# A change to a kernel

A Trainium2 kernel in raw Bass. Each change is traced through the code before it is run; then its result is given, and at the end why.

## The inputs

From the reference program:

~~~python
kernel_name = 'mk_flamingo_gated_d1_seqx_r4_3f2243'
~~~

The reference program's inputs, by name, type and shape:

~~~text
x: float32 [8, 112, 512]
ctx_2048: float32 [8, 375, 512]
g_xattn: float32 [1]
g_ffn: float32 [1]
L0_xattn_ln_w: float32 [512]
L0_xattn_ln_b: float32 [512]
L0_xattn_wq: float32 [2048, 512]
L0_xattn_wq_scale: float32 []
L0_xattn_q_in_scale: float32 [512]
L0_xattn_wqx: float32 [2048, 512]
L0_xattn_wqx_scale: float32 []
L0_xattn_qx_in_scale: float32 [512]
L0_xattn_wk: float32 [1024, 512]
L0_xattn_wk_scale: float32 []
L0_xattn_k_in_scale: float32 [512]
L0_xattn_wv: float32 [1024, 512]
L0_xattn_wv_scale: float32 []
L0_xattn_v_in_scale: float32 [512]
L0_xattn_w_kv_x: float32 [2048, 512]
L0_xattn_qln_w: float32 [128]
L0_xattn_qln_b: float32 [128]
L0_xattn_kln_w: float32 [128]
L0_xattn_kln_b: float32 [128]
L0_xattn_qxln_w: float32 [128]
L0_xattn_qxln_b: float32 [128]
L0_xattn_kxln_w: float32 [128]
L0_xattn_kxln_b: float32 [128]
L0_xattn_wproj: float32 [512, 4096]
L0_xattn_proj_w_scale: float32 []
L0_xattn_proj_in_scale: float32 []
L0_xattn_proj_smooth: float32 [4096]
L0_ffn_Wr: float32 [512, 8]
L0_ffn_Wg: float32 [8, 512, 512]
L0_ffn_Wu: float32 [8, 512, 512]
L0_ffn_Wd: float32 [8, 512, 512]
~~~

## The kernel

This version passes the check below. Parts that the changes do not touch are left out, as marked.

~~~python
from contextlib import ExitStack
import concourse.bass as bass
from concourse import mybir
F32 = mybir.dt.float32
F32R = mybir.dt.float32r
BF16 = mybir.dt.bfloat16
U16 = mybir.dt.uint16
U32 = mybir.dt.uint32
ALU = mybir.AluOpType
ACT = mybir.ActivationFunctionType
AX = mybir.AxisListType.X
P = 128
B, T, D = 8, 112, 512
TC, NC = 375, 3
CT = TC // NC
KB = D // P
NH, G, HD = 16, 8, 128
HPG = NH // G
GP = 4
HP = NH // GP
NT = B * T
EX, FF = 8, 512
FB = FF // P
# ... lines 24 to 29 stand in the diff
CQ, CQX, CK, CKX, CVX, CV = 0, 512, 1024, 1280, 1536, 1792
WC = 2048
LNC = 1536
V_LNW, V_LNB, V_SQ, V_SQX, V_SK, V_SV = 0, 4, 8, 12, 16, 20
V_QW, V_QB, V_KW, V_KB, V_QXW, V_QXB, V_KXW, V_KXB = range(24, 32)
NV = 32
S_WQ, S_WQX, S_WK, S_WV, S_PIN, S_PW, S_GX, S_GF = range(8)
# ... lines 37 to 42 stand in the diff
        def ps(ctx, name, shape, dt=F32):
            return ctx.enter_context(nc.psum_tensor(name, shape, dt))
        def sem(ctx, name):
            return ctx.enter_context(nc.semaphore(name))
        vec = sb(top, "vec", [P, NV])
        scal = sb(top, "scal", [P, 8])
        gate = sb(top, "gate", [P, 2])
        proj_scale = sb(top, "proj_scale", [P, 1])
# ... lines 51 to 56 stand in the diff
        with ExitStack() as c:
            xq = sb(c, "xq", [P, 4, KB, NT], BF16)
# ... lines 59 to 61 left out
            weights = CentredWeights(c, sb, sem, w_in, shared, wsc, wmul)
            with ExitStack() as c0:
                quantise_inputs(nc, c0, sb, ps, sem, x, vecs, scalars, smooth, vec, scal, gate,
# ... lines 65 to 82 stand in the diff
        self.raw = shared[:, :].rearrange("p (k n) -> p k n", k=KB)
        self.mean = sb(c, "w_mean", [P, KB, LNC // HD])
# ... lines 85 to 89 left out
    def fetch(self, sp, g, k):
        sp.dma_start(self.raw[:, k, :], self.w_in[g, :, k, :]).then_inc(self.in_done, 16)
    def means(self, v, g, k):
# ... lines 93 to 96 left out
        v.tensor_reduce(mean, self.raw[:, bass.ds(k, 1), 0:LNC].rearrange("p a (h d) -> p (a h) d", d=HD),
                        AX, ALU.add).then_inc(self.sum, 1)
        v.wait_ge(self.sum, 4 * g + k + 1)
        v.tensor_tensor(mean, mean, self.wmul[:, bass.ds(k, 1), :].rearrange("p a b -> p (a b)"),
                        ALU.mult).then_inc(self.mu, 1)
    def centre(self, act, g, k, part):
# ... lines 103 to 106 left out
        for h in range(4 * part, 4 * part + 4):
            cols = self.raw[:, block_k, h * HD:(h + 1) * HD].rearrange("p a b -> p (a b)")
# ... lines 109 to 112 left out
            else:
                act.activation(cols, cols, ACT.Identity, bias=mean)
        if part == 2:
            cols = self.raw[:, block_k, CV:WC].rearrange("p a b -> p (a b)")
            act.activation(cols, cols, ACT.Copy, scale=self.wsc[:, 3, block_k]).then_inc(self.cen, 1)
# ... lines 118 to 139 stand in the diff
    NORMS = []
    for j in range(TJ + LAG):
        if j < TJ:
            NORMS.append((0, j))
# ... lines 144 to 147 left out
    xs = sb(c, "xs", [P, TJ, D])
# ... lines 149 to 161 left out
    const_done = sem(c, "const_done")
    pool_self = sem(c, "pool_self")
# ... lines 164 to 174 left out
    y_done = sem(c, "y_done")
# ... lines 176 to 189 left out
    def _(pool):
# ... lines 191 to 194 left out
        pool.affine_select(out=ident[:, :], in_=ident[:, :], compare_op=ALU.not_equal, fill=1.0,
                           base=0, pattern=[[-1, P]], channel_multiplier=1).then_inc(const_done, 1)
# ... lines 197 to 203 left out
    def _(act):
# ... lines 205 to 219 left out
        for n in range(4):
            if n >= 2:
                act.wait_ge(round_done, n - 1)
            for k in range(KB):
                last = act.activation(yq[:, n % 2, k, :], hT[:, k, :], ACT.Copy, scale=inv[:, n, k:k + 1])
# ... lines 225 to 243 left out
    def _(v):
        count = [0]
        def link(ins):
            count[0] += 1
            ins.then_inc(dve, 1)
            v.wait_ge(dve, count[0])
# ... lines 250 to 267 left out
        for n in range(4):
            last = v.tensor_scalar(wsc[:, n, :], vec[:, V_SQ + 4 * n:V_SQ + 4 * n + 4],
                                   scal[:, S_WQ + n:S_WQ + n + 1], None, ALU.mult)
        link(last)
        for n, (lo, hi) in enumerate(((0, 4), (4, 8), (8, 10))):
            last = v.tensor_scalar(wmul[:, :, lo:hi], wsc[:, n, :].unsqueeze(2).to_broadcast([P, KB, hi - lo]),
                                   -1.0 / HD, None, ALU.mult)
        v.memset(wmul[:, :, 10:12], -1.0 / HD)
        for col in (V_KW, V_KB, V_KXW, V_KXB):
            last = v.tensor_scalar(vec[:, col:col + 1], vec[:, col:col + 1], SCALE, None, ALU.mult)
# ... lines 278 to 283 left out
        for n in range(4):
            v.wait_ge(y_done, n + 1)
            round_fp8(v, link, flat(xq[:, n, :, :]), flat(yq[:, n % 2, :, :]), flat(ye[:, :, :]),
                      flat(ysum[:, :, :])).then_inc(round_done, 1)
def flat(ap):
    return ap.rearrange("p a b -> p (a b)")
def round_fp8(v, link, out, y, e, total):
    link(v.tensor_scalar(y, y, FP8_MAX, -FP8_MAX, ALU.min, ALU.max))
    link(v.tensor_scalar(e.bitcast(U16), y.bitcast(U16), 0x7F80, None, ALU.bitwise_and))
    link(v.tensor_scalar(e, e, 2.0 ** -6, 1.5 * 2.0 ** 4, ALU.max, ALU.mult))
    link(v.tensor_tensor(total, y, e, ALU.add))
    return v.tensor_tensor(out, total, e, ALU.subtract)
# ... lines 296 to 302 stand in the diff
    smg = sb(c, "smg", [P, 8])
    c_raw = sb(c, "c_raw", [P, NC, KB, CT])
# ... lines 305 to 358 left out
    ex_done = sem(c, "ex_done")
# ... lines 360 to 386 left out
    def _(sp):
        def load_w(gp):
            for k in range(KB):
                sp.wait_ge(wl_done[k], gp + 1)
                sp.wait_ge(wh_done, 4 * gp + k + 1)
                weights.fetch(sp, gp, k)
# ... lines 393 to 396 left out
        def store(st):
            sp.wait_ge(ct_done, st + 1)
            sp.dma_start(catd[st], cat[:, :]).then_inc(cat_out, 16)
        sp.sem_inc(cat_out, 16)
        for gp in range(GP):
            s0 = gp * B
            for b in range(2):
                for k in range(NC):
# ... lines 405 to 410 stand in the diff
                for k in range(KB):
                    sp.wait_ge(wl_done[k], GP + 1)
                    sp.wait_ge(wh_done, 4 * GP + k + 1)
                for n in range(4):
                    sp.dma_start(shared[:, n * D:(n + 1) * D], wproj[0, n]).then_inc(wp_load[n], 16)
                sp.wait_ge(cat_out, 16 * (B + 1))
                sp.dma_start(cat_tile(shared), catd[0:B].rearrange("b p n -> p b n")
                             ).then_inc(cat_load[0], 16)
            with sp.Fori(2, B) as b:
                for k in range(NC):
                    load_c(s0 + b, b, k)
                store(s0 + b - 2)
        store(GP * B - 2)
        store(GP * B - 1)
# ... lines 425 to 430 stand in the diff
        pool.sem_inc(rs_done, 6)
        def rstd(s, j):
            rows, lo, hi = STAT[j]
            pool.wait_ge(rd_done, 6 * (s + 1) + j + 1)
            pool.tensor_tensor(va[0:rows, lo:hi], ss[0:rows, lo:hi], epst[0:rows, lo:hi],
                               ALU.add).then_inc(va_done, 1)
# ... lines 437 to 440 left out
        def c_low(s, k):
            pool.wait_ge(ch_done, 3 * (s + 1) + k + 1)
            pool.wait_ge(pj_rdy, 6 * s + 4 + k)
            pool.tensor_tensor(flat(c_lo[:, k, :, :]), flat(c_raw[:, k, :, :]),
                               flat(c_hi[:, k, :, :]).bitcast(F32), ALU.subtract).then_inc(cl_done, 1)
        def w_low(g, k):
            pool.wait_ge(wh_done, 4 * (g + 1) + k + 1)
            pool.tensor_tensor(w_lo[:, k, :], w_raw[:, k, :], w_hi[:, k, :].bitcast(F32),
                               ALU.subtract).then_inc(wl_done[k], 1)
# ... lines 450 to 463 left out
    def _(act):
# ... lines 465 to 478 left out
        def take(s, j, par):
            bank = p_proj[:, j % 2, :]
            act.wait_ge(pj_rdy, 6 * (s + 1) + j + 1)
            act.wait_ge(tr_rdy, 10 * s + (j + 1 if j < 3 else 5))
            if j < 2:
                act.activation((nq, nqx)[j][0:T, :], bank[0:T, :], ACT.Copy)
                n, rows = 512, T
            elif j == 2:
                act.wait_ge(ou_rdy, 2 * s)
                act.activation(nk[0:T, :], bank[0:T, 0:256], ACT.Copy)
                act.activation(val[0:T, par, :], bank[0:T, 256:512], ACT.Copy)
                n, rows = 256, T
            else:
                act.activation(nkx[0:CT, j - 3, :], bank[0:CT, 0:256], ACT.Copy)
                act.activation(valx[0:CT, par, j - 3, :], bank[0:CT, 256:512], ACT.Copy)
                n, rows = 256, CT
            act.wait_ge(rd_done, 6 * (s + 1) + j - 1)
            act.activation(sq[0:rows, j % 2, 0:n], bank[0:rows, 0:n], ACT.Square,
                           scale=float(HD) ** -0.5).then_inc(pj_done, 1)
        def turned(t, n):
# ... lines 499 to 503 left out
            dst = (qT[:, :], qxT[:, :], kT[:, :], kxT[:, 0, :], kxT[:, 1, :])[n]
# ... lines 505 to 507 left out
        def exp_self(t):
# ... lines 509 to 511 left out
            for h in range(HP):
                last = act.activation(pself[0:T, h, :], p_self[0:T, h * T:(h + 1) * T], ACT.Exp,
# ... lines 514 to 675 left out
    def _(v):
# ... lines 677 to 695 left out
        def inputs(s, b):
            v.wait_ge(pj_rdy, 6 * s + 3)
            for n in range(4):
                last = v.tensor_copy(xqs[:, n, :, :], xq[:, n, :, bass.ds(b * T, T)])
            last.then_inc(xqs_done, 1)
        def sums(s, j):
            rows, lo, hi = STAT[j]
# ... lines 703 to 707 left out
        def scale(s, j):
            rows, lo, hi = STAT[j]
# ... lines 710 to 825 left out
        with v.Fori(0, 3) as i:
            s = s0 + 2 * i
            step(s + 1, 2 * i + 2, s, None, False, None)
            step(s + 2, 2 * i + 3, s + 1, None, False, None)
        step(s0 + 7, None, s0 + 6, None, False, None)
# ... lines 831 to 838 stand in the diff
    w_lo = sb(c, "p_lo", [P, 2, D], F32R)
# ... lines 840 to 846 stand in the diff
    shift = sb(c, "shift", [P, TJ])
    acc = ps(c, "p_acc", [P, TJ, D])
# ... lines 849 to 854 left out
    x1_done = sem(c, "x1_done")
# ... lines 856 to 858 left out
    rstd_pow = sem(c, "rstd_pow")
    rstd_done = sem(c, "rstd_done1")
# ... lines 861 to 867 stand in the diff
    def _(sp):
        def load_cat(i, r):
            sp.dma_start(cat[r], catd[(2 * i + r) * B:(2 * i + r + 1) * B].rearrange("b p n -> p b n")
                         ).then_inc(cat_load[r], 16)
        def load_w(i, n):
            sp.wait_ge(hi_done, N * (i + 1) + n - 3)
            sp.wait_ge(lo_done, N * (i + 1) + n - 3)
            sp.dma_start(w_raw[:, n % 4, :], wproj[2 * i + n // NB, n % NB]).then_inc(w_load[n % 4], 16)
        load_cat(0, 1)
# ... lines 877 to 884 stand in the diff
                load_cat(1, n // NB)
            load_w(1, n)
            if n == NB:
                for m in range(3):
                    ffn.fetch(sp, W, 0, m)
    @block.gpsimd
    def _(pool):
        for j in range(TJ):
            one = slice(j, j + 1)
            pool.wait_ge(stat_done, j + 1)
            pool.tensor_tensor(rstd[:, one], mv[:, j, 1:2], mhalf[:, 0:1], ALU.pow).then_inc(rstd_pow, 1)
            pool.wait_ge(rstd_pow, j + 1)
            pool.tensor_tensor(shift[:, one], mv[:, j, 0:1], rstd[:, one], ALU.mult).then_inc(rstd_done, 1)
# ... lines 898 to 905 stand in the diff
                act.wait_ge(mm_done, N * (i + 1) + n - 1)
                act.activation(w_hi[:, n % 2, :], w_raw[:, n % 4, :], ACT.Copy).then_inc(hi_done, 1)
        ffn.high(act, 0, 0)
        ffn.high(act, 0, 1)
        for j in range(TJ):
            act.wait_ge(rstd_done, j + 1)
            act.activation(xs[:, j, :], x1[:, j, :], ACT.Identity, bias=shift[:, j:j + 1],
                           scale=rstd[:, j:j + 1]).then_inc(norm_done, 1)
        for n in range(2 * KB):
            k, (lo, hi) = n % KB, GROUP[n // KB]
# ... lines 916 to 922 stand in the diff
        def ready(i, n):
            pe.wait_ge(hi_done, N * (i + 1) + n + 1)
            pe.wait_ge(lo_done, N * (i + 1) + n + 1)
            pe.wait_ge(cr_done, N * (i + 1) + n + 1)
        def block_of(n, j, first=False, last=False):
# ... lines 928 to 939 left out
        for j in range(TJ):
            block_of(N - 2, j)
            block_of(N - 1, j, last=True).then_inc(acc_done, 1)
        pe.wait_ge(x1_done, 2)
        for n in range(2 * KB):
# ... lines 945 to 951 stand in the diff
            t.then_inc(tr_done, 1)
    @block.vector
# ... lines 954 to 961 stand in the diff
                v.wait_ge(cat_load[r], 16 * (i + 1))
# ... lines 963 to 966 left out
                v.tensor_tensor(w_lo[:, n % 2, :], w_raw[:, n % 4, :], w_hi[:, n % 2, :].bitcast(F32),
                                ALU.subtract).then_inc(lo_done, 1)
        ffn.low(v, 0, 0)
        ffn.low(v, 0, 1)
        v.wait_ge(x_in, 16)
        for j in range(TJ + 2):
# ... lines 973 to 979 stand in the diff
            if j >= 2:
                v.wait_ge(bn_done, j - 1)
                v.bn_aggr(mv[:, j - 2, :], st[:, j - 2, :]).then_inc(ag_done, 1)
# ... lines 983 to 1146 stand in the diff
            ins.then_inc(dve, 1)
            v.wait_ge(dve, count[0])
        def route():
            v.wait_ge(lg_rdy, 1)
            lp = p_lg[:, 0:TJ * EX].rearrange("p (b e) -> p b e", e=EX)
            link(v.tensor_reduce(m1[:, :], lp, AX, ALU.max))
            v.tensor_tensor(lg[:, :, :], lp, m1[:, :].unsqueeze(2).to_broadcast([P, TJ, EX]),
                            ALU.subtract).then_inc(lg_cen, 1)
            v.wait_ge(ex_done, 1)
            link(v.tensor_reduce(m1[:, :], pr[:, :, :], AX, ALU.add))
            link(v.reciprocal(m1[:, :], m1[:, :]))
            link(v.tensor_tensor(pr[:, :, :], pr[:, :, :], m1[:, :].unsqueeze(2).to_broadcast([P, TJ, EX]),
                                 ALU.mult))
            for j in range(TJ):
                last = v.max(top[:, j, :], pr[:, j, :])
            link(last)
            for j in range(TJ):
# ... lines 1164 to 1208 stand in the diff
    from concourse.bass_utils import run_bass_kernel_spmd
    a = {k: np.asarray(v) for k, v in inputs.items()}
    L = "L0_xattn_"
# ... lines 1212 to 1224 left out
    order = (1, 2, 0, 3)
    wproj = a[L + "wproj"].T.reshape(2, GP, 2, HPG, P, D).transpose(*order, 4, 5).reshape(GP, 8, P, D)
# ... lines 1227 to 1235 left out
    for name, v in arrays.items():
        v = np.ascontiguousarray(v)
        feed[f"in_{name}"] = v
        args.append(nc.dram_tensor(f"in_{name}", v.shape, mybir.dt.from_np(v.dtype), kind="ExternalInput").ap())
# ... lines 1240 to 1243 left out
~~~

## The check

Each version is built for the chip and then run in the instruction-level simulator with its race detector on. The run must end, and the outputs must be finite and agree with the reference within bounds. A version can fail by a data race, a semaphore race, a deadlock, NaN or inf, wrong values, a read of memory that it has not written, or a refusal by the build. The simulator fills memory that was never written with NaN and refuses most reads of bytes that still belong to an earlier tile.

## Change 1, to the kernel above

~~~diff
--- before.py
+++ after.py
@@ -24,6 +24,8 @@
 HALF = NT // 2
 TJ = NT // P
 GROUP = ((0, 4), (4, TJ))
+TI = 2 * TJ + EX - 1
+SLOTS = EX * NT + P
 EPS = 1e-5
 SCALE = float(HD) ** -0.5
 FP8_MAX = 448.0
@@ -37,6 +39,8 @@
 def transformer_block(nc, x, ctxT, vecs, scalars, smooth, w_in, wproj, Wr, Wg, Wu, Wd, out):
     catd = nc.dram_tensor("cat_scratch", (GP * B, P, 8 * T), BF16)
     cat_w = catd.ap() if hasattr(catd, "ap") else catd
+    rows_in = nc.dram_tensor("rows_in", (SLOTS, D), F32).ap()
+    rows_out = nc.dram_tensor("rows_out", (SLOTS, D), F32).ap()
     with ExitStack() as top:
         def sb(ctx, name, shape, dt=F32):
             return ctx.enter_context(nc.sbuf_tensor(name, shape, dt))
@@ -51,6 +55,9 @@
         ident = sb(top, "ident", [P, P])
         mhalf = sb(top, "mhalf", [P, 16])
         epst = sb(top, "epst", [P, 16])
+        zero = sb(top, "zero", [P, D])
+        zero_done = sem(top, "zero_done")
+        cleared = sem(top, "cleared")
         shared = sb(top, "shared", [P, KB * WC])
         wp_load = [sem(top, f"wp_load{r}") for r in range(4)]
         cat_load = [sem(top, f"cat_load{r}") for r in range(2)]
@@ -65,18 +72,18 @@
                                 proj_scale, ident, mhalf, epst, xq, smi, weights)
             with ExitStack() as c1:
                 attention(nc, c1, sb, ps, sem, ctxT, wproj, cat_w, vec, ident, mhalf, epst, xq, smi,
-                          weights, shared, wp_load, cat_load)
+                          weights, shared, wp_load, cat_load, rows_in, zero, zero_done, cleared)
         with ExitStack() as c:
             x1 = sb(c, "x1", [P, TJ, D])
-            xT = sb(c, "xT", [P, KB, NT])
-            xhi = sb(c, "xhi", [P, KB, NT], F32R)
-            xlo = sb(c, "xlo", [P, KB, NT], F32R)
+            wr = sb(c, "wr", [P, KB, EX])
+            wr_in = sem(c, "wr_in")
             ffn = SplitWeights(c, sb, sem)
             with ExitStack() as c2:
-                projection(nc, c2, sb, ps, sem, x, wproj, cat_w, (Wg, Wu, Wd), ident, mhalf,
-                           proj_scale, x1, xT, xhi, xlo, shared, wp_load, cat_load, ffn)
+                projection(nc, c2, sb, ps, sem, x, wproj, cat_w, (Wg, Wu, Wd), Wr, ident, mhalf,
+                           proj_scale, x1, wr, wr_in, shared, wp_load, cat_load, ffn)
             with ExitStack() as c3:
-                experts(nc, c3, sb, ps, sem, Wr, (Wg, Wu, Wd), gate, x1, xT, xhi, xlo, ffn, out)
+                experts(nc, c3, sb, ps, sem, (Wg, Wu, Wd), gate, ident, x1, wr, wr_in, shared, ffn,
+                        rows_in, rows_out, cleared, out)
 class CentredWeights:
     def __init__(self, c, sb, sem, w_in, shared, wsc, wmul):
         self.w_in, self.wsc, self.wmul = w_in, wsc, wmul
@@ -118,22 +125,30 @@
 class SplitWeights:
     def __init__(self, c, sb, sem):
         self.raw = [sb(c, f"raw_{n}", [P, KB, FF]) for n in "gud"]
-        self.hi = [sb(c, f"hi_{n}", [P, KB, FF], F32R) for n in "gud"]
-        self.lo = [sb(c, f"lo_{n}", [P, KB, FF], F32R) for n in "gud"]
+        self.hi = [[sb(c, f"hi_{n}0", [P, KB, FF], F32R)] for n in "gud"]
+        self.lo = [[sb(c, f"lo_{n}0", [P, KB, FF], F32R)] for n in "gud"]
         self.load = [sem(c, f"load_{n}") for n in "gud"]
         self.h_done = [sem(c, f"hi_done_{n}") for n in "gud"]
         self.l_done = [sem(c, f"lo_done_{n}") for n in "gud"]
+    def second_slot(self, c, sb):
+        for n, name in enumerate("gud"):
+            self.hi[n].append(sb(c, f"hi_{name}1", [P, KB, FF], F32R))
+            self.lo[n].append(sb(c, f"lo_{name}1", [P, KB, FF], F32R))
     def fetch(self, sp, W, e, n):
-        sp.dma_start(self.raw[n][:, :, :], W[n][e].rearrange("(k p) f -> p k f", p=P)
-                     ).then_inc(self.load[n], 16)
-    def high(self, act, e, n):
-        act.wait_ge(self.load[n], 16 * (e + 1))
-        act.activation(flat(self.hi[n][:, :, :]), flat(self.raw[n][:, :, :]), ACT.Copy
+        which = W[n][e] if isinstance(e, int) else W[n][bass.ds(e, 1)].rearrange("a k f -> (a k) f")
+        sp.dma_start(self.raw[n][:, :, :], which.rearrange("(k p) f -> p k f", p=P)).then_inc(self.load[n], 16)
+    def high(self, act, i, n):
+        act.wait_ge(self.load[n], 16 * (i + 1))
+        act.activation(flat(self.hi[n][i % 2][:, :, :]), flat(self.raw[n][:, :, :]), ACT.Copy
                        ).then_inc(self.h_done[n], 1)
-    def low(self, v, e, n):
-        v.wait_ge(self.h_done[n], e + 2)
-        v.tensor_tensor(flat(self.lo[n][:, :, :]), flat(self.raw[n][:, :, :]),
-                        flat(self.hi[n][:, :, :]).bitcast(F32), ALU.subtract).then_inc(self.l_done[n], 1)
+    def low(self, eng, i, n):
+        eng.wait_ge(self.h_done[n], i + 1)
+        eng.tensor_tensor(flat(self.lo[n][i % 2][:, :, :]), flat(self.raw[n][:, :, :]),
+                          flat(self.hi[n][i % 2][:, :, :]).bitcast(F32), ALU.subtract).then_inc(self.l_done[n], 1)
+def normed_rows(shared):
+    return shared[:, KB * WC - TJ * D:].rearrange("p (j d) -> p j d", j=TJ)
+def normed_channels(shared):
+    return shared[:, 0:KB * NT].rearrange("p (k n) -> p k n", k=KB)
 def quantise_inputs(nc, c, sb, ps, sem, x, vecs, scalars, smooth, vec, scal, gate, proj_scale,
                     ident, mhalf, epst, xq, smi, weights):
     LAG = 3
@@ -296,7 +311,7 @@
 def cat_tile(shared):
     return shared[:, 4 * D:4 * D + B * 4 * T].bitcast(BF16).rearrange("p (b n) -> p b n", b=B)
 def attention(nc, c, sb, ps, sem, ctxT, wproj, catd, vec, ident, mhalf, epst, xq, smi,
-              weights, shared, wp_load, cat_load):
+              weights, shared, wp_load, cat_load, rows_in, zero, zero_done, cleared):
     w_raw, w_cen = weights.raw, weights.cen
     w_hi = sb(c, "w_hi", [P, KB, WC], F32R)
     w_lo = sb(c, "w_lo", [P, KB, WC], F32R)
@@ -405,6 +420,12 @@
                     load_c(s0 + b, b, k)
                 if gp > 0:
                     store(s0 + b - 2)
+            if gp == 0:
+                sp.wait_ge(zero_done, 1)
+                for e in range(EX):
+                    sp.dma_start(rows_in[e * NT:(e + 1) * NT, :].rearrange("(j p) d -> p j d", p=P),
+                                 zero[:, :].unsqueeze(1).to_broadcast([P, TJ, D])).then_inc(cleared, 16)
+                sp.dma_start(rows_in[EX * NT:SLOTS, :], zero[:, :]).then_inc(cleared, 16)
             if gp + 1 < GP:
                 load_w(gp + 1)
             else:
@@ -425,6 +446,7 @@
         sp.wait_ge(cat_out, 16 * (GP * B + 1))
     @block.gpsimd
     def _(pool):
+        pool.memset(zero[:, :], 0.0).then_inc(zero_done, 1)
         pool.sem_inc(cl_done, 3)
         pool.sem_inc(wl_done[KB - 1], 1)
         pool.sem_inc(va_done, 6)
@@ -831,8 +853,8 @@
         step(None, None, s0 + 7, None, False, None)
 STAT = ((T, 0, 4), (T, 4, 8), (T, 8, 10), (CT, 10, 12), (CT, 12, 14), (CT, 14, 16))
 TURNED = (HP * T, HP * T, 2 * T, TC, TC)
-def projection(nc, c, sb, ps, sem, x, wproj, catd, W, ident, mhalf, proj_scale,
-               x1, xT, xhi, xlo, shared, w_load, cat_load, ffn):
+def projection(nc, c, sb, ps, sem, x, wproj, catd, W, Wr, ident, mhalf, proj_scale,
+               x1, wr, wr_in, shared, w_load, cat_load, ffn):
     NB = 8
     w_raw = shared[:, 0:4 * D].rearrange("p (r d) -> p r d", r=4)
     w_hi = sb(c, "p_hi", [P, 2, D], F32R)
@@ -840,7 +862,8 @@
     odd = sb(c, "p_cat", [P, B, NB * T], BF16)
     cat = (cat_tile(shared), odd[:, :, :])
     catr = sb(c, "p_catr", [P, 2, NT], F32R)
-    xs = sb(c, "xs1", [P, TJ, D])
+    xs = normed_rows(shared)
+    xT = normed_channels(shared)
     st = sb(c, "st1", [P, TJ, 6])
     mv = sb(c, "mv1", [P, TJ, 2])
     rstd = sb(c, "rstd1", [P, TJ])
@@ -861,7 +884,6 @@
     norm_done = sem(c, "norm_done1")
     tr_done = sem(c, "tr_done1")
     xT_done = sem(c, "xT_done")
-    xh_done = sem(c, "xh_done")
     block = c.enter_context(nc.Block())
     N = 2 * NB
     @block.sync
@@ -877,8 +899,9 @@
         for n in range(4, N):
             load_w(0, n)
             if n == 7:
-                sp.dma_start(xs[:, :, :], x.rearrange("b t d -> (b t) d").rearrange("(j p) d -> p j d", p=P)
+                sp.dma_start(x1[:, :, :], x.rearrange("b t d -> (b t) d").rearrange("(j p) d -> p j d", p=P)
                              ).then_inc(x_in, 16)
+                sp.dma_start(wr[:, :, :], Wr.rearrange("(k p) e -> p k e", p=P)).then_inc(wr_in, 16)
         for n in range(N):
             if n % NB == 0:
                 sp.wait_ge(cr_done, N + NB * (n // NB + 1))
@@ -898,8 +921,6 @@
     @block.scalar
     def _(act):
         act.sem_inc(hi_done, N)
-        for n in range(3):
-            act.sem_inc(ffn.h_done[n], 1)
         with act.Fori(0, GP // 2) as i:
             for n in range(N):
                 act.wait_ge(w_load[n % 4], 64 * i + 16 * (n // 4 + 1))
@@ -916,7 +937,6 @@
             cols = slice(lo * P, hi * P)
             act.wait_ge(tr_done, n + 1)
             act.activation(xT[:, k, cols], acc[:, n % 2, 0:(hi - lo) * P], ACT.Copy).then_inc(xT_done, 1)
-            act.activation(xhi[:, k, cols], acc[:, n % 2, 0:(hi - lo) * P], ACT.Copy).then_inc(xh_done, 1)
     @block.tensor
     def _(pe):
         pe.sem_inc(mm_done, N)
@@ -945,7 +965,7 @@
             k, (lo, hi) = n % KB, GROUP[n // KB]
             pe.wait_ge(norm_done, hi)
             if n >= 2:
-                pe.wait_ge(xh_done, n - 1)
+                pe.wait_ge(xT_done, n - 1)
             for j in range(lo, hi):
                 t = pe.transpose(acc[:, n % 2, (j - lo) * P:(j - lo + 1) * P], xs[:, j, k * P:(k + 1) * P],
                                  ident[:, :])
@@ -954,8 +974,6 @@
     def _(v):
         v.sem_inc(lo_done, N)
         v.sem_inc(cr_done, N)
-        for n in range(3):
-            v.sem_inc(ffn.l_done[n], 1)
         with v.Fori(0, GP // 2) as i:
             for n in range(N):
                 r, j = n // NB, n % NB
@@ -973,7 +991,7 @@
             if j < TJ:
                 v.wait_ge(acc_done, j + 1)
                 v.scalar_tensor_tensor(out=x1[:, j, :], in0=acc[:, j, :], scalar=proj_scale[:, 0:1],
-                                       in1=xs[:, j, :], op0=ALU.mult, op1=ALU.add).then_inc(x1_done, 1)
+                                       in1=x1[:, j, :], op0=ALU.mult, op1=ALU.add).then_inc(x1_done, 1)
             if 1 <= j <= TJ:
                 v.wait_ge(x1_done, j)
                 v.bn_stats(st[:, j - 1, :], x1[:, j - 1, :]).then_inc(bn_done, 1)
@@ -983,164 +1001,280 @@
                 v.wait_ge(ag_done, j - 1)
                 v.tensor_scalar(mv[:, j - 2, 0:1], mv[:, j - 2, 0:1], -1.0, None, ALU.mult)
                 v.tensor_scalar(mv[:, j - 2, 1:2], mv[:, j - 2, 1:2], EPS, None, ALU.add).then_inc(stat_done, 1)
-        for n in range(2 * KB):
-            k, (lo, hi) = n % KB, GROUP[n // KB]
-            cols = slice(lo * P, hi * P)
-            v.wait_ge(xh_done, n + 1)
-            v.tensor_tensor(xlo[:, k, cols], xT[:, k, cols], xhi[:, k, cols].bitcast(F32), ALU.subtract)
-def experts(nc, c, sb, ps, sem, Wr, W, gate, x1, xT, xhi, xlo, ffn, out):
+def experts(nc, c, sb, ps, sem, W, gate, ident, x1, wr, wr_in, shared, ffn, rows_in, rows_out, cleared, out):
+    ffn.second_slot(c, sb)
     hi, lo, h_done, l_done = ffn.hi, ffn.lo, ffn.h_done, ffn.l_done
-    sg = sb(c, "sg", [P, 2, HALF])
-    hf = sb(c, "hf", [P, 2, HALF])
-    hhi = sb(c, "hhi", [P, FB, NT], F32R)
-    hlo = sb(c, "hlo", [P, FB, NT], F32R)
-    ce = sb(c, "ce", [P, TJ])
-    coef = sb(c, "coef", [P, TJ, EX])
-    wr = sb(c, "wr", [P, KB, EX])
+    xs, xT = normed_rows(shared), normed_channels(shared)
+    back = shared[:, 0:2 * TJ * D].rearrange("p (n d) -> p n d", n=2 * TJ)
     lg = sb(c, "lg", [P, TJ, EX])
     pr = sb(c, "pr", [P, TJ, EX])
     m1 = sb(c, "m1", [P, TJ])
     top = sb(c, "top", [P, TJ, EX])
     idx = sb(c, "idx", [P, TJ, EX], U32)
     idf = sb(c, "idf", [P, TJ, EX])
-    iota = sb(c, "iota", [P, EX])
-    sel = sb(c, "sel", [P, TJ, EX])
-    pg = ps(c, "pg", [P, 2, 512])
-    pu = ps(c, "pu", [P, 2, 512])
-    pd = ps(c, "pd", [P, 2, 512])
+    one_hot = sb(c, "one_hot", [P, 2, TJ, EX])
+    chosen = sb(c, "chosen", [P, TJ, EX], BF16)
+    place = sb(c, "place", [P, TJ, EX])
+    picked = sb(c, "picked", [P, 2, TJ, EX])
+    slot_f = sb(c, "slot_f", [P, 2, TJ])
+    slot = sb(c, "slot", [P, 2, TJ], U32)
+    full = sb(c, "full", [P, EX, TJ])
+    n_tiles = sb(c, "n_tiles", [P, EX])
+    upto = sb(c, "upto", [P, EX, EX])
+    end = sb(c, "end", [P, EX])
+    past = sb(c, "past", [P, TI, EX])
+    before = sb(c, "before", [P, TI, EX])
+    of_tile = sb(c, "of_tile", [P, 2, TI])
+    tab = sb(c, "tab", [P, 2, TI], U32)
+    expert_no = sb(c, "expert_no", [P, EX])
+    expert_row = sb(c, "expert_row", [P, EX])
+    tile_no = sb(c, "tile_no", [P, TI])
+    tile_row = sb(c, "tile_row", [P, TI])
+    block_row = sb(c, "block_row", [P, TJ])
+    le = sb(c, "le", [P, EX, EX])
+    tri = sb(c, "tri", [P, P])
+    tri_bf = sb(c, "tri_bf", [P, P], BF16)
+    ones_bf = sb(c, "ones_bf", [P, P], BF16)
+    xr = sb(c, "xr", [P, 2, D])
+    xh = sb(c, "xh", [P, 2, KB, P], F32R)
+    xl = sb(c, "xl", [P, 2, KB, P], F32R)
+    sg = sb(c, "sg", [P, FF])
+    hf = sb(c, "hf", [P, FF])
+    hh = sb(c, "hh", [P, FB, P], F32R)
+    hl = sb(c, "hl", [P, FB, P], F32R)
+    y = sb(c, "y", [P, 2, D])
+    pg = ps(c, "pg", [P, 512])
+    pu = ps(c, "pu", [P, 512])
+    pd = ps(c, "pd", [P, 512])
+    p_x = ps(c, "p_x", [P, 512])
+    p_h = ps(c, "p_h", [P, 512])
     p_lg = ps(c, "p_lg", [P, 512])
-    gu_rdy = sem(c, "gu_rdy")
+    p_rank = ps(c, "p_rank", [P, 512])
+    p_count = ps(c, "p_count", [P, 512])
+    const_done = sem(c, "const_done2")
+    pool_self = sem(c, "pool_self2")
+    lg_rdy = sem(c, "lg_rdy")
+    lg_cen = sem(c, "lg_cen")
+    ex_done = sem(c, "lg_exp")
+    chosen_done = sem(c, "chosen_done")
+    rank_rdy = sem(c, "rank_rdy")
+    slot_done = sem(c, "slot_done")
+    tab_done = sem(c, "tab_done")
+    scattered = sem(c, "scattered")
+    dve = sem(c, "dve_chain2")
+    xr_in = [sem(c, f"xr_in{r}") for r in range(2)]
+    tx_rdy = sem(c, "tx_rdy")
+    xh_done = sem(c, "xh_done")
+    xl_done = sem(c, "xl_done")
+    g_rdy = sem(c, "g_rdy")
+    u_rdy = sem(c, "u_rdy")
     sg_done = sem(c, "sg_done")
-    hm_done = sem(c, "hm_done")
+    hf_done = sem(c, "hf_done")
+    th_rdy = sem(c, "th_rdy")
     hh_done = sem(c, "hh_done")
     hl_done = sem(c, "hl_done")
     dn_rdy = sem(c, "dn_rdy")
-    ac_done = sem(c, "ac_done")
-    ce_done = sem(c, "ce_done")
+    y_done = sem(c, "y_done2")
+    y_out = [sem(c, f"y_out{r}") for r in range(2)]
+    fetched = [sem(c, f"fetched{n}") for n in range(2 * TJ)]
+    x2_done = sem(c, "x2_done")
     stored = sem(c, "stored")
-    wr_in = sem(c, "wr_in")
-    iota_done = sem(c, "iota_done")
-    lg_rdy = sem(c, "lg_rdy")
-    lg_cen = sem(c, "lg_cen")
-    ex_done = sem(c, "lg_exp")
-    dve = sem(c, "dve_chain2")
     block = c.enter_context(nc.Block())
     tokens = out.rearrange("b t d -> (b t) d")
     @block.sync
     def _(sp):
-        sp.dma_start(wr[:, :, :], Wr.rearrange("(k p) e -> p k e", p=P)).then_inc(wr_in, 16)
-        with sp.Fori(1, EX) as e:
-            for n in range(3):
-                sp.wait_ge(h_done[n], e + 1)
-                sp.wait_ge(l_done[n], e + 1)
-                ffn.fetch(sp, W, e, n)
+        sp.wait_ge(tab_done, 1)
+        def expert_of(i):
+            return sp.value_load(tab[0:1, 1, i:i + 1], min_val=0, max_val=EX - 1)
+        def row_of(i):
+            return sp.value_load(tab[0:1, 0, i:i + 1], min_val=0, max_val=EX * NT)
+        def load_rows(i, row):
+            if i >= 2:
+                sp.wait_ge(tx_rdy, i - 1)
+            sp.dma_start(xr[:, i % 2, :], rows_in[bass.ds(row, P), :]).then_inc(xr_in[i % 2], 16)
+        def load_w(i, n, e):
+            sp.wait_ge(h_done[n], i)
+            sp.wait_ge(l_done[n], i)
+            ffn.fetch(sp, W, e, n)
+        def store(i, row):
+            sp.wait_ge(y_done, i + 1)
+            sp.dma_start(rows_out[bass.ds(row, P), :], y[:, i % 2, :]).then_inc(y_out[i % 2], 16)
+        e = expert_of(1)
+        load_w(1, 0, e)
+        load_w(1, 1, e)
+        rows = {0: row_of(0), 1: row_of(1)}
+        sp.wait_ge(scattered, 16 * 2 * TJ)
+        load_rows(0, rows[0])
+        load_rows(1, rows[1])
+        for i in range(TI):
+            if i + 1 < TI:
+                load_w(i + 1, 2, e)
+            if i + 2 < TI:
+                e = expert_of(i + 2)
+                load_w(i + 2, 0, e)
+                rows[i + 2] = row_of(i + 2)
+                load_rows(i + 2, rows[i + 2])
+                load_w(i + 2, 1, e)
+            if i >= 1:
+                store(i - 1, rows.pop(i - 1))
+        store(TI - 1, rows.pop(TI - 1))
         for j in range(TJ):
-            sp.wait_ge(ac_done, TJ * EX + j + 1)
+            sp.wait_ge(x2_done, 2 * j + 2)
             sp.dma_start(tokens[j * P:(j + 1) * P, :], x1[:, j, :]).then_inc(stored, 16)
         sp.wait_ge(stored, 16 * TJ)
     @block.gpsimd
     def _(pool):
-        pool.iota(iota[:, :], pattern=[[1, EX]], base=0, channel_multiplier=0,
-                  allow_small_or_imprecise_dtypes=True).then_inc(iota_done, 1)
+        pool.iota(expert_no[:, :], pattern=[[1, EX]], base=0, channel_multiplier=0,
+                  allow_small_or_imprecise_dtypes=True).then_inc(pool_self, 1)
+        pool.iota(expert_row[:, :], pattern=[[NT, EX]], base=0, channel_multiplier=0,
+                  allow_small_or_imprecise_dtypes=True).then_inc(pool_self, 1)
+        pool.iota(tile_no[:, :], pattern=[[1, TI]], base=0, channel_multiplier=0,
+                  allow_small_or_imprecise_dtypes=True).then_inc(pool_self, 1)
+        pool.iota(tile_row[:, :], pattern=[[P, TI]], base=0, channel_multiplier=0,
+                  allow_small_or_imprecise_dtypes=True).then_inc(pool_self, 1)
+        pool.iota(block_row[:, :], pattern=[[P, TJ]], base=0, channel_multiplier=0,
+                  allow_small_or_imprecise_dtypes=True).then_inc(pool_self, 1)
+        pool.memset(le[:, :, :], 1.0).then_inc(pool_self, 1)
+        pool.memset(tri[:, :], 1.0).then_inc(pool_self, 1)
+        pool.memset(ones_bf[:, :], 1.0).then_inc(pool_self, 1)
+        pool.wait_ge(pool_self, 8)
+        pool.affine_select(out=le[:, :, :], in_=le[:, :, :], compare_op=ALU.is_ge, fill=0.0, base=0,
+                           pattern=[[1, EX], [-1, EX]], channel_multiplier=0).then_inc(pool_self, 1)
+        pool.affine_select(out=tri[:, :], in_=tri[:, :], compare_op=ALU.is_gt, fill=0.0, base=0,
+                           pattern=[[1, P]], channel_multiplier=-1).then_inc(pool_self, 1)
+        pool.wait_ge(pool_self, 10)
+        pool.tensor_copy(tri_bf[:, :], tri[:, :]).then_inc(const_done, 1)
+        pool.wait_ge(cleared, 16 * (EX + 1))
+        pool.wait_ge(slot_done, 1)
+        for j in range(TJ):
+            for r in range(2):
+                pool.indirect_dma_start(
+                    out=rows_in[:, :], out_offset=bass.IndirectOffsetOnAxis(ap=slot[:, r, j:j + 1], axis=0),
+                    in_=xs[:, j, :], in_offset=None).then_inc(scattered, 16)
+        for i in range(1, TI):
+            if i >= 2:
+                pool.wait_ge(u_rdy, i - 1)
+            ffn.low(pool, i, 1)
+        for r in range(2):
+            pool.wait_ge(y_out[r], 16 * ((TI + 1 - r) // 2))
+        for j in range(TJ):
+            for r in range(2):
+                pool.indirect_dma_start(
+                    out=back[:, 2 * j + r, :], out_offset=None, in_=rows_out[:, :],
+                    in_offset=bass.IndirectOffsetOnAxis(ap=slot[:, r, j:j + 1], axis=0)
+                ).then_inc(fetched[2 * j + r], 16)
     @block.scalar
     def _(act):
-        act.sem_inc(sg_done, 8)
-        act.sem_inc(hh_done, 8)
-        def split(e, n):
-            if n < 2:
-                act.wait_ge(gu_rdy, 8 * e + 8)
-            else:
-                act.wait_ge(dn_rdy, TJ * e + TJ)
-            ffn.high(act, e, n)
-        def silu(e, m):
-            act.wait_ge(gu_rdy, 8 * (e + 1) + m + 1)
-            act.wait_ge(hm_done, 8 * (e + 1) + m - 1)
-            act.activation(sg[:, m % 2, :], pg[:, m % 2, 0:HALF], ACT.Silu).then_inc(sg_done, 1)
-        def high(e, m):
-            act.wait_ge(hm_done, 8 * (e + 1) + m + 1)
-            act.wait_ge(dn_rdy, TJ * e + TJ)
-            act.activation(hhi[:, m % FB, m // FB * HALF:(m // FB + 1) * HALF], hf[:, m % 2, :],
-                           ACT.Copy).then_inc(hh_done, 1)
-        def expert(e, first=False, last=False):
-            silu(e, 0)
-            split(e, 2)
-            for m in range(1, 8):
-                high(e, m - 1)
-                silu(e, m)
-            high(e, 7)
-            if first:
-                act.wait_ge(lg_cen, 1)
-                act.activation(pr[:, :, :], lg[:, :, :], ACT.Exp).then_inc(ex_done, 1)
-            if not last:
-                split(e + 1, 0)
-                split(e + 1, 1)
-        expert(0, first=True)
-        with act.Fori(1, EX - 1) as e:
-            expert(e)
-        expert(EX - 1, last=True)
+        act.wait_ge(lg_cen, 1)
+        act.activation(pr[:, :, :], lg[:, :, :], ACT.Exp).then_inc(ex_done, 1)
+        def rows_high(i):
+            act.wait_ge(tx_rdy, i + 1)
+            if i >= 2:
+                act.wait_ge(u_rdy, i - 1)
+            act.activation(flat(xh[:, i % 2, :, :]), p_x[:, :], ACT.Copy).then_inc(xh_done, 1)
+        def inner_high(i):
+            act.wait_ge(th_rdy, i + 1)
+            if i >= 1:
+                act.wait_ge(dn_rdy, i)
+            act.activation(flat(hh[:, :, :]), p_h[:, :], ACT.Copy).then_inc(hh_done, 1)
+        def take(i):
+            act.wait_ge(dn_rdy, i + 1)
+            if i >= 2:
+                act.wait_ge(y_out[i % 2], 16 * (i // 2))
+            act.activation(y[:, i % 2, :], pd[:, :], ACT.Copy).then_inc(y_done, 1)
+        rows_high(0)
+        for i in range(TI):
+            if i >= 1:
+                inner_high(i - 1)
+            if i >= 2:
+                act.wait_ge(dn_rdy, i - 1)
+            ffn.high(act, i, 2)
+            act.wait_ge(g_rdy, i + 1)
+            if i >= 1:
+                act.wait_ge(hf_done, i)
+            act.activation(sg[:, :], pg[:, :], ACT.Silu).then_inc(sg_done, 1)
+            if i + 1 < TI:
+                if i >= 1:
+                    act.wait_ge(g_rdy, i)
+                ffn.high(act, i + 1, 0)
+                rows_high(i + 1)
+                if i >= 1:
+                    act.wait_ge(u_rdy, i)
+                ffn.high(act, i + 1, 1)
+            if i >= 1:
+                take(i - 1)
+        inner_high(TI - 1)
+        take(TI - 1)
     @block.tensor
     def _(pe):
-        pe.sem_inc(gu_rdy, 8)
-        pe.sem_inc(dn_rdy, TJ)
-        def expert(e, first=False):
-            for m in range(8):
-                f, h = m % FB, m // FB
-                if m == 0:
-                    for n in range(2):
-                        pe.wait_ge(h_done[n], e + 2)
-                        pe.wait_ge(l_done[n], e + 2)
-                pe.wait_ge(hm_done, 8 * (e + 1) + m - 1)
-                for n, bank in ((0, pg), (1, pu)):
-                    for i in range(3 * KB):
-                        k = i // 3
-                        w, a = ((hi, xhi), (hi, xlo), (lo, xhi))[i % 3]
-                        mm = pe.matmul(bank[:, m % 2, 0:HALF], w[n][:, k, f * P:(f + 1) * P],
-                                       a[:, k, h * HALF:(h + 1) * HALF], start=(i == 0), stop=(i == 3 * KB - 1))
-                mm.then_inc(gu_rdy, 1)
-            if first:
-                pe.wait_ge(wr_in, 16)
-                for j in range(TJ):
-                    for k in range(KB):
-                        mm = pe.matmul(p_lg[:, j * EX:(j + 1) * EX], xT[:, k, j * P:(j + 1) * P], wr[:, k, :],
-                                       start=(k == 0), stop=(k == KB - 1))
-                mm.then_inc(lg_rdy, 1)
-            pe.wait_ge(h_done[2], e + 2)
-            pe.wait_ge(l_done[2], e + 2)
-            for j in range(TJ):
-                if j == 0:
-                    pe.wait_ge(hl_done, 8 * (e + 1) + FB)
-                elif (j + 1) * P > HALF >= j * P:
-                    pe.wait_ge(hl_done, 8 * (e + 1) + 2 * FB)
-                pe.wait_ge(ac_done, TJ * (e + 1) + j - 1)
-                for i in range(3 * FB):
-                    k = i // 3
-                    a, w = ((hhi, hi), (hhi, lo), (hlo, hi))[i % 3]
-                    mm = pe.matmul(pd[:, j % 2, :], a[:, k, j * P:(j + 1) * P], w[2][:, k, :],
-                                   start=(i == 0), stop=(i == 3 * FB - 1))
-                mm.then_inc(dn_rdy, 1)
-        expert(0, first=True)
-        with pe.Fori(1, EX) as e:
-            expert(e)
+        pe.wait_ge(wr_in, 16)
+        for j in range(TJ):
+            for k in range(KB):
+                mm = pe.matmul(p_lg[:, j * EX:(j + 1) * EX], xT[:, k, j * P:(j + 1) * P], wr[:, k, :],
+                               start=(k == 0), stop=(k == KB - 1))
+        mm.then_inc(lg_rdy, 1)
+        pe.wait_ge(const_done, 1)
+        pe.wait_ge(chosen_done, 1)
+        for j in range(TJ):
+            pe.matmul(p_count[:, 0:EX], ones_bf[:, :], chosen[:, j, :], start=(j == 0), stop=(j == TJ - 1))
+        ranks = p_rank[:, 0:TJ * EX].rearrange("p (j e) -> p j e", e=EX)
+        pe.matmul(p_rank[:, 0:TJ * EX], tri_bf[:, :], flat(chosen[:, :, :]), start=True, stop=False,
+                  skip_group_check=True)
+        for j in range(TJ - 1):
+            mm = pe.matmul(ranks[:, j + 1:TJ, :], ones_bf[:, :],
+                           chosen[:, j, :].unsqueeze(1).to_broadcast([P, TJ - 1 - j, EX]),
+                           start=False, stop=(j == TJ - 2), skip_group_check=True)
+        mm.then_inc(rank_rdy, 1)
+        def turn_rows(i):
+            pe.wait_ge(xr_in[i % 2], 16 * (i // 2 + 1))
+            if i >= 1:
+                pe.wait_ge(xl_done, i)
+            for k in range(KB):
+                mm = pe.transpose(p_x[:, k * P:(k + 1) * P], xr[:, i % 2, k * P:(k + 1) * P], ident[:, :])
+            mm.then_inc(tx_rdy, 1)
+        def up(i, n):
+            bank, done = ((pg, g_rdy), (pu, u_rdy))[n]
+            pe.wait_ge(h_done[n], i + 1)
+            pe.wait_ge(l_done[n], i + 1)
+            if i >= 1:
+                pe.wait_ge((sg_done, hf_done)[n], i)
+            for m in range(3 * KB):
+                k = m // 3
+                a, w = ((xh, hi), (xh, lo), (xl, hi))[m % 3]
+                mm = pe.matmul(bank[:, :], a[:, i % 2, k, :], w[n][i % 2][:, k, :],
+                               start=(m == 0), stop=(m == 3 * KB - 1))
+            mm.then_inc(done, 1)
+        def down(i):
+            pe.wait_ge(h_done[2], i + 1)
+            pe.wait_ge(l_done[2], i + 1)
+            pe.wait_ge(hl_done, i + 1)
+            if i >= 1:
+                pe.wait_ge(y_done, i)
+            for m in range(3 * FB):
+                k = m // 3
+                a, w = ((hh, hi), (hh, lo), (hl, hi))[m % 3]
+                mm = pe.matmul(pd[:, :], a[:, k, :], w[2][i % 2][:, k, :],
+                               start=(m == 0), stop=(m == 3 * FB - 1))
+            mm.then_inc(dn_rdy, 1)
+        turn_rows(0)
+        for i in range(TI):
+            pe.wait_ge(xh_done, i + 1)
+            pe.wait_ge(xl_done, i + 1)
+            up(i, 0)
+            up(i, 1)
+            if i + 1 < TI:
+                turn_rows(i + 1)
+            if i >= 1:
+                down(i - 1)
+            pe.wait_ge(hf_done, i + 1)
+            if i >= 1:
+                pe.wait_ge(hl_done, i)
+            for k in range(FB):
+                mm = pe.transpose(p_h[:, k * P:(k + 1) * P], hf[:, k * P:(k + 1) * P], ident[:, :])
+            mm.then_inc(th_rdy, 1)
+        down(TI - 1)
     @block.vector
     def _(v):
-        v.sem_inc(hm_done, 8)
-        v.sem_inc(hl_done, 8)
-        v.sem_inc(ac_done, TJ)
-        def product(e, m):
-            v.wait_ge(sg_done, 8 * (e + 1) + m + 1)
-            v.wait_ge(hh_done, 8 * (e + 1) + m - 1)
-            v.tensor_tensor(hf[:, m % 2, :], sg[:, m % 2, :], pu[:, m % 2, 0:HALF], ALU.mult).then_inc(hm_done, 1)
-        def low(e, m):
-            v.wait_ge(hh_done, 8 * (e + 1) + m + 1)
-            cols = slice(m // FB * HALF, (m // FB + 1) * HALF)
-            v.tensor_tensor(hlo[:, m % FB, cols], hf[:, m % 2, :], hhi[:, m % FB, cols].bitcast(F32),
-                            ALU.subtract).then_inc(hl_done, 1)
-        def add(e, j):
-            v.wait_ge(dn_rdy, TJ * (e + 1) + j + 1)
-            if j == 0:
-                v.wait_ge(ce_done, e + 1)
-            v.scalar_tensor_tensor(out=x1[:, j, :], in0=pd[:, j % 2, :], scalar=ce[:, j:j + 1],
-                                   in1=x1[:, j, :], op0=ALU.mult, op1=ALU.add).then_inc(ac_done, 1)
         count = [0]
         def link(ins):
             count[0] += 1
@@ -1164,45 +1298,95 @@
                 last = v.max_index(idx[:, j, :], top[:, j, :], pr[:, j, :])
             link(last)
             link(v.tensor_copy(idf[:, :, :], idx[:, :, :]))
+            v.wait_ge(const_done, 1)
+            no = expert_no[:, :].unsqueeze(1).to_broadcast([P, TJ, EX])
+            for r in range(2):
+                last = v.tensor_tensor(one_hot[:, r, :, :], no,
+                                       idf[:, :, r].unsqueeze(2).to_broadcast([P, TJ, EX]), ALU.is_equal)
+            link(last)
+            v.tensor_tensor(chosen[:, :, :], one_hot[:, 0, :, :], one_hot[:, 1, :, :],
+                            ALU.add).then_inc(chosen_done, 1)
+        def tiles():
+            v.wait_ge(rank_rdy, 1)
+            link(v.tensor_tensor(full[:, :, :], p_count[:, 0:EX].unsqueeze(2).to_broadcast([P, EX, TJ]),
+                                 block_row[:, :].unsqueeze(1).to_broadcast([P, EX, TJ]), ALU.is_gt))
+            link(v.tensor_reduce(n_tiles[:, :], full[:, :, :], AX, ALU.add))
+            link(v.tensor_scalar(n_tiles[:, 0:1], n_tiles[:, 0:1], 1.0, None, ALU.max))
+            link(v.tensor_tensor(upto[:, :, :], n_tiles[:, :].unsqueeze(1).to_broadcast([P, EX, EX]),
+                                 le[:, :, :], ALU.mult))
+            link(v.tensor_reduce(end[:, :], upto[:, :, :], AX, ALU.add))
+            link(v.tensor_tensor(past[:, :, :], end[:, :].unsqueeze(1).to_broadcast([P, TI, EX]),
+                                 tile_no[:, :].unsqueeze(2).to_broadcast([P, TI, EX]), ALU.is_le))
+            v.tensor_reduce(of_tile[:, 1, :], past[:, :, :], AX, ALU.add)
+            link(v.tensor_tensor(before[:, :, :], past[:, :, :],
+                                 n_tiles[:, :].unsqueeze(1).to_broadcast([P, TI, EX]), ALU.mult))
+            link(v.tensor_reduce(of_tile[:, 0, :], before[:, :, :], AX, ALU.add))
+            link(v.scalar_tensor_tensor(out=of_tile[:, 0, :], in0=of_tile[:, 0, :], scalar=-float(P),
+                                        in1=tile_row[:, :], op0=ALU.mult, op1=ALU.add))
+            link(v.scalar_tensor_tensor(out=of_tile[:, 0, :], in0=of_tile[:, 1, :], scalar=float(NT),
+                                        in1=of_tile[:, 0, :], op0=ALU.mult, op1=ALU.add))
+            v.tensor_scalar(of_tile[:, 1, :], of_tile[:, 1, :], EX - 1.0, None, ALU.min)
+            link(v.tensor_scalar(of_tile[:, 0, :], of_tile[:, 0, :], float(EX * NT), None, ALU.min))
+            v.tensor_copy(tab[:, :, :], of_tile[:, :, :]).then_inc(tab_done, 1)
+        def slots():
+            link(v.tensor_tensor(place[:, :, :], p_rank[:, 0:TJ * EX].rearrange("p (b e) -> p b e", e=EX),
+                                 expert_row[:, :].unsqueeze(1).to_broadcast([P, TJ, EX]), ALU.add))
+            for r in range(2):
+                last = v.tensor_tensor(picked[:, r, :, :], one_hot[:, r, :, :], place[:, :, :], ALU.mult)
+            link(last)
+            link(v.tensor_reduce(slot_f[:, :, :], picked[:, :, :, :], AX, ALU.add))
+            v.tensor_copy(slot[:, :, :], slot_f[:, :, :]).then_inc(slot_done, 1)
+        def gates():
             link(v.tensor_tensor(m1[:, :], top[:, :, 0], top[:, :, 1], ALU.add))
             link(v.reciprocal(m1[:, :], m1[:, :]))
             link(v.tensor_scalar(m1[:, :], m1[:, :], gate[:, 1:2], None, ALU.mult))
             link(v.tensor_tensor(top[:, :, :], top[:, :, :], m1[:, :].unsqueeze(2).to_broadcast([P, TJ, EX]),
                                  ALU.mult))
-            v.wait_ge(iota_done, 1)
-            io = iota[:, :].unsqueeze(1).to_broadcast([P, TJ, EX])
-            for r, dst in ((0, coef), (1, sel)):
-                link(v.tensor_tensor(dst[:, :, :], io, idf[:, :, r].unsqueeze(2).to_broadcast([P, TJ, EX]),
-                                     ALU.is_equal))
-                link(v.tensor_tensor(dst[:, :, :], dst[:, :, :],
-                                     top[:, :, r].unsqueeze(2).to_broadcast([P, TJ, EX]), ALU.mult))
-            link(v.tensor_tensor(coef[:, :, :], coef[:, :, :], sel[:, :, :], ALU.add))
-        def expert(e, first=False, last=False):
-            product(e, 0)
-            ffn.low(v, e, 2)
-            for m in range(1, 8):
-                low(e, m - 1)
-                product(e, m)
-            low(e, 7)
-            if first:
-                route()
-            v.wait_ge(ac_done, TJ * e + TJ)
-            v.tensor_copy(ce[:, :], coef[:, :, bass.ds(e, 1)].rearrange("p j e -> p (j e)")
-                          ).then_inc(ce_done, 1)
-            add(e, 0)
-            add(e, 1)
-            if not last:
-                ffn.low(v, e + 1, 0)
-            add(e, 2)
-            add(e, 3)
-            if not last:
-                ffn.low(v, e + 1, 1)
-            for j in range(4, TJ):
-                add(e, j)
-        expert(0, first=True)
-        with v.Fori(1, EX - 1) as e:
-            expert(e)
-        expert(EX - 1, last=True)
+        def rows_low(i):
+            v.wait_ge(xh_done, i + 1)
+            if i >= 2:
+                v.wait_ge(u_rdy, i - 1)
+            v.tensor_tensor(flat(xl[:, i % 2, :, :]), p_x[:, :], flat(xh[:, i % 2, :, :]).bitcast(F32),
+                            ALU.subtract).then_inc(xl_done, 1)
+        def inner_low(i):
+            v.wait_ge(hh_done, i + 1)
+            if i >= 1:
+                v.wait_ge(dn_rdy, i)
+            v.tensor_tensor(flat(hl[:, :, :]), p_h[:, :], flat(hh[:, :, :]).bitcast(F32),
+                            ALU.subtract).then_inc(hl_done, 1)
+        def product(i):
+            v.wait_ge(sg_done, i + 1)
+            v.wait_ge(u_rdy, i + 1)
+            if i >= 1:
+                v.wait_ge(th_rdy, i)
+            v.tensor_tensor(hf[:, :], sg[:, :], pu[:, :], ALU.mult).then_inc(hf_done, 1)
+        route()
+        tiles()
+        slots()
+        rows_low(0)
+        for i in range(TI):
+            if i >= 1:
+                inner_low(i - 1)
+            if i >= 2:
+                v.wait_ge(dn_rdy, i - 1)
+            ffn.low(v, i, 2)
+            if i + 1 < TI:
+                if i >= 1:
+                    v.wait_ge(g_rdy, i)
+                ffn.low(v, i + 1, 0)
+            product(i)
+            if i == 0:
+                gates()
+            if i + 1 < TI:
+                rows_low(i + 1)
+        inner_low(TI - 1)
+        for j in range(TJ):
+            for r in range(2):
+                v.wait_ge(fetched[2 * j + r], 16)
+                if r == 1:
+                    v.wait_ge(x2_done, 2 * j + 1)
+                v.scalar_tensor_tensor(out=x1[:, j, :], in0=back[:, 2 * j + r, :], scalar=top[:, j, r:r + 1],
+                                       in1=x1[:, j, :], op0=ALU.mult, op1=ALU.add).then_inc(x2_done, 1)
 def kernel(**inputs):
     import numpy as np
     import concourse.bacc as bacc
~~~

### Trace

1. Hunks in order.
- Constants: NT=896, TJ=7, so TI=14+8-1=21 and SLOTS=7168+128=7296.
- DRAM: `rows_in` and `rows_out`, 7296 x 512.
- Top level: `zero`, `zero_done`, `cleared`. xT/xhi/xlo are gone; `wr` moves up.
- `SplitWeights`: two hi/lo slots, pre-increments dropped. `normed_rows` and `normed_channels` are views of `shared`.
- Attention: memset of `zero`, nine clearing DMAs.
- Projection: x lands in x1, xs and xT live in `shared`, `xh_done` is removed.
- Experts: rewritten as routing, scatter, 21 unrolled tiles, gather, combine.

2. Space in experts. `shared` 32768, `zero` 2048, small constants about 1000; x1 14336, wr 128, ffn raw/hi/lo 73728; second slots 49152; xr, xh, xl, y 4096 each, sg, hf, hh, hl 2048 each, so 24576; routing tables about 6300. The sum is about 204000 bytes against about 212992 usable. PSUM: pg, pu, pd, p_x, p_h, p_lg, p_rank, p_count fill exactly eight banks. Both fit.

3. Aliases in `shared`. xs is columns 4608..8191, xT 0..3583, w_raw 0..2047, the cat tile 2048..5631. Does xs[:,0] overwrite cat while it is read? Vector makes its copies and `lo_done` before its x1 loop, and xs waits on `rstd_done`, which follows x1. xT follows `tr_done`, after that. `back` covers 0..7167: xT was read before `lg_rdy`, on which `slot_done` depends; xs was read by the scatters, and Pool reaches the gather only after `y_out`, issued by sync after `sp.wait_ge(scattered, 16 * 2 * TJ)`. Both closed.

4. Removed increments. `high(act,0,n)` raises h_done to 1, and `low` now waits `i + 1` = 1. `load_w(1,0)` waits h_done and l_done >= 1. Weight 2 of expert 0 is split in experts trip 0, and `load_w(1,2)` waits for that. Counts agree. PE waits `xT_done` n-1, and that copy is now the last reader of the acc bank.

5. Routing arithmetic. le[a,b]=1 for a>=b, so `end` is the cumulative tile count. past[i,e] = end[e] <= i; its sum is the expert and `before` sums to the first tile. The row is 896*expert + 128*(i-start). tri[p,c]=1 for c>p, so the rank counts earlier tokens, and the ones matmuls add earlier blocks inside a bank opened by one start=True. Expert 0 is forced to at least one tile, matching its prefetched weights. The total is at most 21. Correct.

6. Clear and scatter. `cleared` reaches 9*16=144, and Pool waits `16 * (EX + 1)` = 144 before scattering. Slots are expert*896+rank, unique across all 14 scatters. `scattered` is awaited only at its full 224. No race between clear, scatter and load.

7. Tile loop, trip 0. PE: up(0,0), up(0,1), turn_rows(1), turn p_h. Act: high(0,2), sg, high(1,0), rows_high(1), high(1,1). Vector: low(0,2), low(1,0), product(0), gates, rows_low(1). Sync: load_w(1,2), load_w(2,0) after h_done[0]>=2, load_rows(2) after tx_rdy>=1, load_w(2,1) after Pool's l_done[1]=2. Each wait is met by something earlier.

8. Trip 10 and the end. high(10,2) overwrites slot 0 after dn_rdy>=9, that is down(8). high(11,0) waits g_rdy>=10, up(9,0). Pool's low(11,1) waits u_rdy>=10. PE down(9) needs hl_done 10 from inner_low(9), at the head of Vector's trip, and y_done 9 from take(8) of Act's previous trip. At trip 20 the loads stop, then inner_high(20), down(20), take(20), store(20). Stores divide 11 and 10, matching `(TI + 1 - r) // 2`. No deadlock.

9. PSUM. p_x: Act reads after tx_rdy, Vector after xh_done, PE rewrites after xl_done. p_h repeats this with hh_done and hl_done. pg, pu and pd are released by sg_done, hf_done and y_done. No pair of engines overlaps on a bank.

10. DRAM stores. Two lines matter: `of_tile[:, 0, :] ... float(EX * NT), None, ALU.min` and `rows_out[bass.ds(row, P), :]`. Every tile past the used ones has expert 8, so its row is clamped to 7168. The stores of all padding tiles therefore write the same rows, 7168..7295. How many are there? Routing fills 1792 places. With counts near 224 per expert two tiles each suffice, 16 used, leaving tiles 16..20; some experts above 256 would still leave several. Only an extreme draw gives fewer than two padding tiles.

11. Is store(18) ordered after store(17)? Issue of store(18) waits only on y_done>=19, from take(18). That take waits `act.wait_ge(y_out[i % 2], 16 * (i // 2))`: y_out[0] >= 144, the ninth even store, tile 16. y_out[1] for store(17) is awaited by take(19), later. PE and Vector do not wait on y_out; Pool waits on it only at the end. No wait path goes from completion of store(17) to issue of store(18).

12. Could the sync queue order them? The Trainium skill's DMA page says two DMAs through the same engine are not ordered; a later descriptor may finish its write before an earlier one, and the ordering available is the completion semaphore. So adjacent padding stores are two writes to the same DRAM bytes with nothing between them. The values agree (zero rows give zero outputs), and no gather reads rows 7168 onward, so results do not suffer, but the accesses still conflict. A detector that follows only overlap in time, or treats one queue as ordered, could miss it.

13. Remaining places. xr_in[r], load[n] and y_out[r] each have one DMA in flight. Gathers read only rows stored by used tiles, after all of y_out. x2_done orders the two in-place adds, and the output store waits 2j+2. SBUF-only operands reach Pool. No further fault.

14. Arithmetic, space, splits and waits hold. The weak place is the shared spill block of rows_out: consecutive padding stores, alternating between two y slots, write the same rows without a completion wait. The forecast is a data race in DRAM, with a pass possible if the detector takes the queue as ordered or sees no overlap.

Verdict before the run: it fails with a data race (chance of passing: 45 in 100).

### Result

The version failed with a data race.

~~~text
RaceCondition: Single-core race (core 0)
WRITE(rows_out) without proper synchronization with prior op WRITE(rows_out) that updates y_out0 to 144, but this WRITE only waited on y_out0 >= 128. Both are SDMA packets (numbered per (queue, engine) ring, over the whole run, in the order their producers registered them): prior is packets on HWDGE queue of SP (qSPDynamicHW) engines 0,1,2,3,4,5,6,7,8,9,10,11,12,13,14,15 (#296 on engine 0); current is packets on HWDGE queue of SP (qSPDynamicHW) engines 0,1,2,3,4,5,6,7,8,9,10,11,12,13,14,15 (#301 on engine 0): same ring (engine 0), but no packet from #296 up to (not including) #301 carries DMB  [cut]
Prior Instruction I-7880 :  SP DMACopy wait:S[y_done2]>=17 out=[dt.float32@rows_out_set:R[SP_tmp_7756][[512, 128], [1, 512]], R64[SP_bcreg1_lo:SP_bcreg1_hi]] in=[dt.float32@y_set:[[1024, 128], [1, 512]], R64[SP_bcreg1_lo:SP_bcreg1_hi]] queue=qSPDynamicHW mode=Copy oob_is_err=True cce_op=AluOpType.bypass single_packet=False ant_dge_precooked=True  update:S[y_out0]+=16
Current Instruction I-7919 :  SP DMACopy wait:S[y_done2]>=18 out=[dt.float32@rows_out_set:R[SP_tmp_7795][[512, 128], [1, 512]], R64[SP_bcreg1_lo:SP_bcreg1_hi]] in=[dt.float32@y_set+512:[[1024, 128], [1, 512]], R64[SP_bcreg1_lo:SP_bcreg1_hi]] queue=qSPDynamicHW mode=Copy oob_is_err=True cce_op=AluOpType.bypass single_packet=False ant_dge_precooked=True  update:S[y_out1]+=16
~~~

## Trying a fix

Steps 10 to 12 found this fault. The message shows it one pair earlier: prior I-7880 is `store(16)`, raising `y_out0` to 144; current I-7919 is `store(17)`, which had waited only for 128. `store` must await the previous store's completion.

~~~diff
--- before.py
+++ after.py
@@ -1098,4 +1098,6 @@
             ffn.fetch(sp, W, e, n)
         def store(i, row):
+            if i >= 1:
+                sp.wait_ge(y_out[(i - 1) % 2], 16 * ((i - 1) // 2 + 1))
             sp.wait_ge(y_done, i + 1)
             sp.dma_start(rows_out[bass.ds(row, P), :], y[:, i % 2, :]).then_inc(y_out[i % 2], 16)
~~~

Before `store(17)`, sync now waits for `y_out[0]` at 144, the full count of `store(16)`; every later pair is ordered likewise. The awaited DMA is already issued, so no deadlock arises, and the next increment of that semaphore is issued after the wait. No space is added. Tiles 18 to 20, the gathers and the combine lay beyond the reported failure and might hide another fault, but their counts trace correctly, so a pass is likely. Chance of passing: 89 in 100.

The patched version passed the check.

The run confirms that waiting for the previous store's full count clears the reported race and that nothing later fails in the check; the patched version was not run on a chip. The patch cures the race but orders more than needed: the 1792 places fill at least 14 tiles, so only pairs from `store(14)` and `store(15)` on can collide. It gives up the overlap of stores to distinct rows. No other printed place needs mending.

## Why change 1 failed

The deciding rule is on the Trainium skill's DMA page: sharing a queue or ring does not order a DMA's write after an earlier DMA's write; a wait for the earlier DMA's full completion count does. Used tiles have distinct rows, all below 7168, so two stores can meet only if both tiles are padding. Before the change there was no `rows_out`: each expert added into `x1`, and the output stores wrote distinct rows.

By the code only the checker objects: padding tiles read zero rows and store zeros, and slots for `back` stay below 7168, so either write order leaves the same result. Not run on a chip.

The trace in hindsight. The forecast was right. Steps 10 and 11 decided it, and they hold. Recounted: 144 for `cleared`, 224 for `scattered`, 11 and 10 stores, and about 204000 bytes all hold. The 16 used tiles in step 10 rest on an assumed draw, which the message fits. The doubt in step 12, whether the detector takes the queue as ordered, is settled: same ring, still unordered. The patched version passed, so no other fault stood behind this one in the check.

To carry over. When run-time row numbers let several stores write the same rows, as where a clamp sends unused tiles to one spill block, check that each such store is ordered after the previous one's full completion count, by its own wait or through a wait it depends on; a per-buffer semaphore over two alternating buffers does not order neighbouring stores, and neither does the shared queue.
